# A change to a kernel

A Trainium2 kernel in raw Bass. Each change is traced through the code before it is run; then its result is given, and at the end why.

## The inputs

The reference program's inputs, by name, type and shape:

~~~text
x: float32 [8, 256, 512]
ctx_2048: float32 [8, 256, 512]
L0_xattn_ssm_kernel: float32 [32, 512]
L0_xattn_D: float32 [32]
L0_ffn_gate_up_packed: int32 [2816, 64]
L0_ffn_gate_up_scales: float16 [4, 2816]
L0_ffn_down_packed: int32 [512, 176]
L0_ffn_down_scales: float16 [11, 512]
~~~

## The kernel

This version passes the check below. Parts that the changes do not touch are left out, as marked.

~~~python
from contextlib import ExitStack
import concourse.bass as bass
from concourse import mybir
F32 = mybir.dt.float32
F16 = mybir.dt.float16
I32 = mybir.dt.int32
ALU = mybir.AluOpType
ACT = mybir.ActivationFunctionType
AX = mybir.AxisListType
RMAX = bass.bass_isa.ReduceOp.max
P = 128
EXPONENT = 0x7F800000
TINY = 1e-30
TAP_BITS = 13
CTX_BITS = 6
XLN_BITS = 11
W_BITS = 11
CODE_BITS = 14
H_BITS = 10
LN_EPS = 1e-5
RMS_EPS = 1e-6
def over(ap, *dims):
    return bass.AP(ap.tensor, ap.offset, [ap.ap[0], *dims])
class Chain:
    def __init__(self, eng, sem):
        self.eng, self.sem, self.base, self.n = eng, sem, 0, 0
    def __call__(self, ins):
        self.n += 1
        ins.then_inc(self.sem, 1)
        self.eng.wait_ge(self.sem, self.base + self.n)
    def enter(self, turn, per_turn):
        self.start, self.per = self.n, per_turn
        self.base, self.n = turn * per_turn + self.start, 0
    def leave(self, turns):
        assert self.n == self.per, (self.n, self.per)
        self.base, self.n = 0, self.start + turns * self.per
def xattn_ffn(nc, x, ctx, ssm_kernel, D, gate_up_packed, gate_up_scales, down_packed, down_scales, out):
    B, HD, L = x.shape
    H = ssm_kernel.shape[0]
    CH = HD // H
    GROUPS = 4
    HG = H // GROUPS
    TOK = HG * CH * B
    NT = TOK // P
    LB = L // P
    HC = CH * B
    ROWS = 12
    HW = ROWS * B
    NP_ = 4 * HC + HC // 2
    I = gate_up_packed.shape[0] // 2
    IT = I // P
    OT = 2 * IT
    PAD = P + L
    WG = gate_up_packed.shape[1]
    WD = down_packed.shape[1]
# ... lines 56 to 59 left out
    with ExitStack() as stack:
        def sb(name, shape, dt):
            return stack.enter_context(nc.sbuf_tensor(name, shape, dt))
        def sem(name):
            return stack.enter_context(nc.semaphore(name))
        xt = sb("xt", [P, 2, NT, L], F32)
        ct = sb("ct", [P, NT, L], F32)
        qn = sb("qn", [P, NT, L], F32)
        cn = sb("cn", [P, NT, L], F32)
# ... lines 69 to 84 left out
        small = sb("small", [P, 16, 4], F32)
# ... lines 86 to 98 left out
        CHUNK = 2 * L
# ... lines 100 to 106 left out
        LATE = 6 * P
# ... lines 108 to 114 left out
        psA = stack.enter_context(nc.psum_tensor("psA", [P, 4, 512], F32))
        psF = stack.enter_context(nc.psum_tensor("psF", [P, 4, 512], F32))
        toe_dram = nc.dram_tensor("toe_scratch", [H, 2 * PAD], F16, kind="Internal").ap()
        pow_dram = nc.dram_tensor("pow_scratch", [H], F32, kind="Internal").ap()
# ... lines 119 to 132 left out
        scale_max = sem("scale_max")
        scale_all = sem("scale_all")
        scales_ready = sem("scales_ready")
        codes_ready = sem("codes_ready")
        whole_ready = sem("whole_ready")
        whi_ready = sem("whi_ready")
        wlo_ready = sem("wlo_ready")
        w_turned = sem("w_turned")
        bank_left = sem("bank_left")
        ctx_scaled = sem("ctx_scaled")
        q_scaled = sem("q_scaled")
        ctx_turned = sem("ctx_turned")
        ctx_placed = sem("ctx_placed")
        q_turned = sem("q_turned")
        q_placed = sem("q_placed")
        prod_done = sem("prod_done")
        kv_hi = sem("kv_hi")
        kv_lo = sem("kv_lo")
        conv_done = sem("conv_done")
# ... lines 152 to 158 left out
        xl_turned = sem("xl_turned")
        xl_placed = sem("xl_placed")
        gate_done = sem("gate_done")
        up_done = sem("up_done")
# ... lines 163 to 167 left out
        y_squared = sem("y_squared")
        result_ready = sem("result_ready")
        dve_link = sem("dve_link")
        pool_link = sem("pool_link")
        DOWN_BLOCKS = ((0, 6), (6, IT))
        chunks = [(False, t, range(t, min(t + 2, OT))) for t in range(0, OT, 2)] \
            + [(True, t, range(*b)) for t in range(4) for b in DOWN_BLOCKS]
        NCH = len(chunks)
        BEFORE = 3
        EARLY = BEFORE + HG + 2
        AFTER = dict(zip(range(EARLY, NCH), (0, 2, 3, 4, 5, 6)))
        assert len(AFTER) == NCH - EARLY == 6
        def banks_of(c):
            return 2 * ((c if c < EARLY else AFTER[c] + 1) % 2)
        def staged(c):
            if c >= EARLY:
                return late_codes, late_whole, late_hi, late_lo, late_signs
            return codes[c % 2], whole[c % 2], w_hi[c % 2], w_lo[c % 2], signs
        def split_views(c, whole_c, parts):
            down, t0, part = chunks[c]
            n = len(part) * (P if down else L)
            if not down:
                return [v[:, 0:n] for v in (whole_c, *parts)]
            return [whole_c[:, 0:n].rearrange("p (w j e) -> p w j e", j=4, e=2)] \
                + [v[:, 0:n].rearrange("p (w e j) -> p w j e", j=4, e=2) for v in parts]
        block = stack.enter_context(nc.Block())
        @block.sync
        def _(sp):
            sp.dma_start(taps, ssm_kernel).then_inc(taps_in, 16)
            sp.dma_start(cst[0:H, 0:1], D.rearrange("(h a) -> h a", a=1)).then_inc(taps_in, 16)
            def load(dst, src, g, s):
                for t in range(NT):
                    sp.dma_start(dst[:, t, :], src[bass.ds(g * NT + t, 1)].rearrange("o r b l -> (o r) b l"))\
                        .then_inc(s, 16)
            sp.dma_start(gs_rows, gate_up_scales.rearrange("g (t o) -> (g t) o", o=P)).then_inc(scales_in, 16)
            sp.dma_start(ds_rows, down_scales.rearrange("g (t o) -> (g t) o", o=P)).then_inc(scales_in, 16)
            load(ct, ctx_t, 0, ctx_in)
            load(xt[:, 0], x_t, 0, x_in)
            sp.wait_ge(taps_ready, 1)
# ... lines 207 to 211 left out
            def load_toeplitz(n, par):
                row = toe_dram[bass.ds(n, 1)]
                sp.dma_start(toe[:, par], bass.AP(row.tensor, row.offset + 1, [[1, P], [PAD, 2], [1, L]]))\
                    .then_inc(toe_in[par], 16)
# ... lines 216 to 218 left out
                load_toeplitz(s, s % 2)
                if s == 0:
                    sp.dma_start(packed_d[:, :, :], down_packed.rearrange("(t o) w -> o t w", o=P)).then_inc(down_in, 16)
            def turn(g, first):
                def load_x(t):
                    if not first:
                        sp.wait_ge(stored[t], 16 * g)
                    sp.dma_start(xt[:, bass.ds((g + 1) % 2, 1), t, :].rearrange("p a l -> p (a l)"),
                                 x_t[bass.ds((g + 1) * NT + t, 1)].rearrange("o r b l -> (o r) b l")).then_inc(x_in, 16)
                load_x(0)
                sp.wait_ge(xl_turned, 4 * g + 4)
                load(ct, ctx_t, g + 1, ctx_in)
                for t in range(1, NT):
                    load_x(t)
                for s in range(HG):
                    sp.wait_ge(conv_done, 8 * g + 7 + s)
                    load_toeplitz(8 * g + 8 + s, s % 2)
            turn(0, True)
            with sp.Fori(1, GROUPS - 1) as g:
                turn(g, False)
        @block.gpsimd
        def _(pool):
# ... lines 241 to 250 left out
            def head(n, s):
                if not isinstance(n, int) or n:
                    pool.wait_ge(kv_lo, n)
                k = kT[:, 0, s, 0:HC]
                nc.gpsimd.tensor_tensor(
                    over(prod[:, 0:1], [NP_, LB], [HC, 4], [1, HC]), over(k, [HG * HW, LB], [0, 4], [1, HC]),
                    over(k, [HG * HW, LB], [B, 4], [1, HC]), ALU.mult)
                nc.gpsimd.tensor_tensor(
                    over(prod[:, 4 * HC:4 * HC + 1], [NP_, LB], [1, HC // 2]), over(k, [HG * HW, LB], [1, HC // 2]),
                    over(kT[:, 0, s, HC // 2:HC], [HG * HW, LB], [1, HC // 2]), ALU.mult).then_inc(prod_done, 1)
            def shape(c, v):
                down, t0, part = chunks[c]
                n = len(part) * (P if down else L)
                return v[:, 0:n].rearrange("p (g k) -> p g k", k=P) if down else \
                    v[:, 0:n].rearrange("p (t g k) -> p t g k", g=4, k=P)
            def scale_weights(c):
                down, t0, part = chunks[c]
                pool.wait_ge(codes_ready, c + 1)
                if c == BEFORE + HG:
                    pool.wait_ge(whi_ready, c)
                if down:
                    at = 4 * OT + 4 * part[0] + t0
                    by = over(sc[:, at:at + 1], [4, len(part)], [0, P])
                else:
                    by = over(sc[:, t0:t0 + 1], [1, len(part)], [OT, 4], [0, P])
                if c >= 2:
                    pool.wait_ge(wlo_ready, c - 1 if c < EARLY else c)
                nc.gpsimd.tensor_tensor(shape(c, staged(c)[1]), shape(c, staged(c)[0]), by, ALU.mult)\
                    .then_inc(whole_ready, 1)
            def low_weights(c):
                w, hi, lo = split_views(c, staged(c)[1], staged(c)[2:4])
                pool.wait_ge(whi_ready, c + 1)
                if c >= 2:
                    pool.wait_ge(w_turned, 2 * c - (2 if c < EARLY else 0))
                nc.gpsimd.tensor_tensor(lo, w, hi, ALU.subtract).then_inc(wlo_ready, 1)
            def low_products(n, par):
                pool.wait_ge(kv_hi, n + 1)
                nc.gpsimd.tensor_tensor(kv[:, par, 1, :], prod[:, :], kv[:, par, 0, :], ALU.subtract).then_inc(kv_lo, 1)
# ... lines 289 to 329 left out
        def _(dve):
            link = Chain(dve, dve_link)
            V = nc.vector
            def col(i):
                return small[:, i, :]
            def rsqrt(v, r, a, hv):
                V.tensor_scalar(hv, v, -0.5, None, ALU.mult)
                link(V.tensor_scalar(r.bitcast(I32), v.bitcast(I32), -0.5, float(0x5F3759DF), ALU.mult, ALU.add))
                for _ in range(3):
                    if v.shape[1] == 1:
                        link(V.scalar_tensor_tensor(a, r, hv, r, ALU.mult, ALU.mult))
                    else:
                        link(V.tensor_tensor(a, r, r, ALU.mult))
                        link(V.tensor_tensor(a, a, hv, ALU.mult))
                    link(V.scalar_tensor_tensor(r, a, 1.5, r, ALU.add, ALU.mult))
            def power(dst, src):
                link(V.tensor_scalar(dst, src, TINY, None, ALU.max))
                link(V.tensor_scalar(dst.bitcast(I32), dst.bitcast(I32), EXPONENT, None, ALU.bitwise_and))
            dve.wait_ge(taps_in, 32)
            dve.wait_ge(zeroed, 1)
            tp = [cst[0:H, i:i + 1] for i in range(4)]
            link(V.tensor_tensor(taps[:, 0:1], taps[:, 0:1], tp[0], ALU.add))
            link(V.tensor_reduce(tp[1], taps, AX.X, ALU.max, apply_absolute_value=True))
            power(tp[1], tp[1])
            link(V.reciprocal(tp[2], tp[1]))
            link(V.tensor_scalar(tp[2], tp[2], 2.0 ** TAP_BITS, None, ALU.mult))
            link(V.tensor_scalar(tp[3], tp[1], 2.0 ** -(TAP_BITS + CTX_BITS), None, ALU.mult))
            link(V.tensor_scalar(taps, taps, tp[2], None, ALU.mult))
            link(V.tensor_copy(pads[:, 0, P:PAD], taps))
            V.tensor_tensor(pads[:, 1, P:PAD], taps, pads[:, 0, P:PAD], ALU.subtract).then_inc(taps_ready, 1)
            def ctx_powers(G):
                dve.wait_ge(ctx_in, 64 * G + 64)
                link(V.tensor_reduce(col(0), ct[:, :, :], AX.X, ALU.max, apply_absolute_value=True))
                power(col(1), col(0))
                link(V.reciprocal(col(2), col(1)))
                link(V.tensor_scalar(col(2), col(2), 2.0 ** CTX_BITS, None, ALU.mult))
            def scale_ctx(G, first):
                for t in range(NT):
                    if t == NT - 1 and not first:
                        dve.wait_ge(result_ready, 4 * G - 4)
                    src = ct[:, t, :].rearrange("p (n l) -> p n l", l=P)
                    dst = cn[:, t, :].rearrange("p (n l) -> p n l", l=P)[:, :, ::-1]
                    last = V.tensor_scalar(dst, src, col(2)[:, t:t + 1], None, ALU.mult)
                last.then_inc(ctx_scaled, 1)
            def moments():
                even, odd = stats[:, :, 1], stats[:, :, 4]
                V.tensor_tensor(col(12), even, odd, ALU.add)
                V.tensor_tensor(col(13), even, odd, ALU.subtract)
                link(V.tensor_tensor(col(4), stats[:, :, 2], stats[:, :, 5], ALU.add))
                V.tensor_scalar(col(12), col(12), 0.5, None, ALU.mult)
                V.tensor_tensor(col(13), col(13), col(13), ALU.mult)
                link(V.tensor_scalar(col(4), col(4), 1.0 / L, LN_EPS, ALU.mult, ALU.add))
                link(V.scalar_tensor_tensor(col(4), col(13), 0.25, col(4), ALU.mult, ALU.add))
                rsqrt(col(4), col(5), col(6), col(7))
            def prep_x(G, slot_x):
                dve.wait_ge(x_in, 64 * G + 64)
                for t in range(NT):
                    last = V.bn_stats(stats[:, t, :], slot_x(t))
                link(last)
                moments()
                link(V.tensor_tensor(col(5), col(5), col(1), ALU.mult))
                for t in range(NT):
                    last = V.tensor_scalar(qn[:, t, :], slot_x(t), col(12)[:, t:t + 1], col(5)[:, t:t + 1],
                                           ALU.subtract, ALU.mult)
                last.then_inc(q_scaled, 1)
            def back_powers(G):
                kg = kc[:, G:G + 1, :] if isinstance(G, int) else kc[:, bass.ds(G, 1), :]
                link(V.scalar_tensor_tensor(col(3), col(1), 2.0 ** -CTX_BITS, kg.rearrange("p a t -> p (a t)"),
                                            ALU.mult, ALU.mult))
            def split_low(n, par):
                dve.wait_ge(kv_hi, n + 1)
                V.tensor_tensor(kv[:, par, 1, :], prod[:, :], kv[:, par, 0, :], ALU.subtract).then_inc(kv_lo, 1)
            def terms(n, s, G):
                dve.wait_ge(conv_done, n + 1)
                if s == 0:
                    dve.wait_ge(q_placed, 4 * G + 4)
                yv, q = psA[:, 0, 0:1], qT[:, 0, s, 0:1]
                qd = qT[:, 0, s, B:B + 1]
                QS, ZS = HG * HW, 8 * HW
# ... lines 409 to 417 left out
            def sum_terms(n, s):
                dve.wait_ge(conv_used, n + 1)
                z8, tail = z[:, :, :, 0:HC], z[:, :, :, HC:HW]
                link(V.tensor_tensor(z8[:, :, 0:4], z8[:, :, 0:4], z8[:, :, 4:8], ALU.add))
                link(V.tensor_tensor(ze[:, :, :, :], tail[:, :, 4:6], tail[:, :, 6:8], ALU.add))
                link(V.tensor_tensor(z8[:, :, 0:2], z8[:, :, 0:2], z8[:, :, 2:4], ALU.add))
                link(V.tensor_tensor(ze[:, :, 0, :], ze[:, :, 0, :], ze[:, :, 1, :], ALU.add))
                a = aT[:, :, s * HC:(s + 1) * HC]
                link(V.tensor_tensor(a, z8[:, :, 0], z8[:, :, 1], ALU.add))
                V.tensor_tensor(a[:, :, 0:HC // 2], a[:, :, 0:HC // 2], ze[:, :, 0, :], ALU.add)\
                    .then_inc(head_summed, 1)
            def post(G, slot_x, between=None):
                for t in range(NT):
                    dve.wait_ge(back_turned, 4 * G + t + 1)
                    if t:
                        dve.wait_ge(x2_ready, 4 * G + t)
                    V.scalar_tensor_tensor(slot_x(t), psA[:, t, :], col(3)[:, t:t + 1], slot_x(t),
                                           ALU.mult, ALU.add).then_inc(x2_ready, 1)
                    if t:
                        V.bn_stats(stats[:, t - 1, :], slot_x(t - 1))
                dve.wait_ge(x2_ready, 4 * G + 4)
                V.memset(col(14), 0.0)
                link(V.bn_stats(stats[:, NT - 1, :], slot_x(NT - 1)))
                if between:
                    between()
                moments()
                link(V.tensor_scalar(col(5), col(5), 2.0 ** XLN_BITS, None, ALU.mult))
                for t in range(NT):
                    V.tensor_scalar(xf[:, t, :].rearrange("p (w j e) -> p w j e", j=4, e=2),
                                    slot_x(t).rearrange("p (w e j) -> p w j e", j=4, e=2),
                                    col(12)[:, t:t + 1], col(5)[:, t:t + 1],
                                    ALU.subtract, ALU.mult).then_inc(xf_ready, 1)
                for t in range(NT):
                    dve.wait_ge(xh_ready, 4 * G + t + 1)
                    V.tensor_tensor(xl[:, t, :], xf[:, t, :], xh[:, t, :], ALU.subtract).then_inc(xl_ready, 1)
            def scales_max():
                dve.wait_ge(scales_turned, 2)
                link(V.tensor_copy(sc[:, :], psF[:, 0, :].bitcast(F16)[:, 0:4 * OT + 4 * IT]))
                V.tensor_reduce(cst[:, 4:5], sc[:, 0:4 * OT], AX.X, ALU.max, apply_absolute_value=True)
                V.tensor_reduce(cst[:, 5:6], sc[:, 4 * OT:], AX.X, ALU.max,
                                apply_absolute_value=True).then_inc(scale_max, 1)
            def scales():
                dve.wait_ge(scale_all, 1)
                power(cst[:, 8:10], cst[:, 6:8])
                link(V.reciprocal(cst[:, 10:12], cst[:, 8:10]))
                big = 2.0 ** (CODE_BITS + W_BITS)
                V.tensor_scalar(sc[:, 0:4 * OT], sc[:, 0:4 * OT], cst[:, 10:11], big, ALU.mult, ALU.mult)
                V.tensor_scalar(sc[:, 4 * OT:], sc[:, 4 * OT:], cst[:, 11:12], big, ALU.mult, ALU.mult)\
                    .then_inc(scales_ready, 1)
                link(V.tensor_scalar(cst[:, 12:13], cst[:, 8:9], 2.0 ** -(XLN_BITS + W_BITS), None, ALU.mult))
                link(V.tensor_scalar(cst[:, 13:14], cst[:, 10:11], 2.0 ** -(XLN_BITS + W_BITS + H_BITS), None, ALU.mult))
                link(V.tensor_tensor(cst[:, 14:15], cst[:, 10:11], cst[:, 10:11], ALU.mult))
                link(V.tensor_tensor(cst[:, 14:15], cst[:, 14:15], cst[:, 11:12], ALU.mult))
                link(V.tensor_scalar(cst[:, 14:15], cst[:, 14:15], 2.0 ** (W_BITS - H_BITS), None, ALU.mult))
                link(V.tensor_tensor(cst[:, 15:16], cst[:, 14:15], cst[:, 14:15], ALU.mult))
                link(V.tensor_scalar(cst[:, 15:16], cst[:, 15:16], RMS_EPS, TINY ** -1, ALU.mult, ALU.min))
            def unpack(c):
                down, t0, part = chunks[c]
                if c >= EARLY:
                    dve.wait_ge(w_turned, 2 * c)
                elif c >= 2:
                    dve.wait_ge(whole_ready, c - 1)
                if down:
                    words = len(part) * P // 8
# ... lines 482 to 487 left out
                if c:
                    dve.wait_ge(codes_ready, c)
                for j in range(4):
                    shift = 9 - 4 * j
                    op = ALU.logical_shift_left if shift > 0 else ALU.logical_shift_right
                    V.tensor_scalar(c32[:, j, :], src, abs(shift), 0x0E000E00, op, ALU.bitwise_and)
                    last = V.tensor_scalar(sign[:, j, :], src, 12 - 4 * j, -0x7FFF8000,
                                           ALU.logical_shift_left, ALU.bitwise_and)
                link(last)
                V.tensor_tensor(c32, c32, sign, ALU.bitwise_or).then_inc(codes_ready, 1)
            def gated(N, p):
                par = p % 2
                dve.wait_ge(up_done, N + 1)
                dve.wait_ge(silu_done, N + 1)
                V.scalar_tensor_tensor(sg[:, par, :], psF[:, 2 * par + 1, :], cst[:, 13:14], sg[:, par, :],
                                       ALU.mult, ALU.mult).then_inc(h_ready, 1)
            def gated_low(N, p):
                dve.wait_ge(h_hi, N + 1)
                V.tensor_tensor(hT[:, p, 1, :], sg[:, p % 2, :], hT[:, p, 0, :], ALU.subtract).then_inc(h_lo, 1)
            def finish(g, t, slot_x):
                dve.wait_ge(y_squared, 4 * g + t + 1)
                v, r, a, hv = (col(i)[:, t:t + 1] for i in (8, 9, 10, 11))
                link(V.tensor_scalar(v, ss[:, t:t + 1], 1.0 / L, cst[:, 15:16], ALU.mult, ALU.add))
                rsqrt(v, r, a, hv)
                V.scalar_tensor_tensor(slot_x(t), y[:, t, :], r, slot_x(t), ALU.mult, ALU.add)\
                    .then_inc(result_ready, 1)
            def first_slot(t):
                return xt[:, 0, t, :]
            scales_max()
            ctx_powers(0)
            scale_ctx(0, True)
            prep_x(0, first_slot)
            scales()
            dve.wait_ge(gu_in, 16)
            unpack(0)
            split_low(0, 0)
            unpack(1)
            dve.wait_ge(pow_in, 16)
            for e in range(2):
                rows = slice(64 * e, 64 * e + 64)
# ... lines 528 to 530 left out
            unpack(2)
            dve.wait_ge(zeroed, 2)
            for s in range(HG):
                terms(s, s, 0)
                unpack(BEFORE + s)
                sum_terms(s, s)
            dve.wait_ge(down_in, 16)
            for c in range(BEFORE + HG, EARLY):
                unpack(c)
            post(0, first_slot)
            unpack(EARLY)
            def slot(g):
                if isinstance(g, int):
                    return lambda t: xt[:, g % 2, t, :]
                return lambda t: xt[:, bass.ds(g % 2, 1), t, :].rearrange("p a l -> p (a l)")
            def gate_up(g, first):
                N, n = IT * g, HG * (g + 1)
                scale_ctx(g + 1, first)
                gated(N, 0)
                gated_low(N, 0)
                if first:
                    unpack(EARLY + 1)
                prep_x(g + 1, slot(g + 1))
                gated(N + 1, 1)
                if not first:
                    split_low(n, 0)
                back_powers(g + 1)
                gated_low(N + 1, 1)
                gated(N + 2, 2)
                for s in range(HG):
                    if first and EARLY + 2 + s < NCH:
                        unpack(EARLY + 2 + s)
                    if first:
                        gated_low(N + s + 2, s + 2)
                    terms(n + s, s, g + 1)
                    if not first:
                        if s + 1 < HG:
                            split_low(n + s + 1, (s + 1) % 2)
                        gated_low(N + s + 2, s + 2)
                    sum_terms(n + s, s)
                    gated(N + s + 3, s + 3)
                gated_low(N + IT - 1, IT - 1)
            def down(g, more):
                post(g + 1, slot(g + 1), lambda: finish(g, 0, slot(g)))
                finish(g, 1, slot(g))
                finish(g, 2, slot(g))
                if more:
                    ctx_powers(g + 2)
                finish(g, 3, slot(g))
            ctx_powers(1)
            gate_up(0, True)
            with dve.Fori(1, GROUPS - 1) as g:
                link.enter(g - 1, LINKS)
                down(g - 1, True)
                gate_up(g, False)
                link.leave(GROUPS - 2)
# ... lines 587 to 591 left out
            for t in range(NT):
                finish(last, t, slot(last))
        @block.scalar
        def _(act):
            S = nc.scalar
            def copy(dst, src):
                return S.activation(dst, src, ACT.Copy)
            def turn_in(dst, turned, placed, G):
                for b in range(LB):
                    act.wait_ge(turned, 4 * G + b + 1)
                    src = psA[:, b, :].rearrange("p (h c) -> p h c", h=HG)
                    copy(dst[:, b, :, 0:HC], src)
                    copy(dst[:, b, :, HC:HW], src[:, :, 0:HC // 2]).then_inc(placed, 1)
            def split_high(n, par):
                act.wait_ge(prod_done, n + 1)
                if not isinstance(n, int) or n >= 2:
                    act.wait_ge(conv_done, n - 1)
                copy(kv[:, par, 0, :], prod[:, :]).then_inc(kv_hi, 1)
            def silu(N, p):
                par = p % 2
                act.wait_ge(gate_done, N + 1)
                if p >= 2:
                    act.wait_ge(h_lo, N - 1)
                S.activation(sg[:, par, :], psF[:, 2 * par, :], ACT.Silu, scale=cst[:, 12:13]).then_inc(silu_done, 1)
            def high(N, p):
                act.wait_ge(h_ready, N + 1)
                copy(hT[:, p, 0, :], sg[:, p % 2, :]).then_inc(h_hi, 1)
            def rows_high(G):
                for t in range(NT):
                    act.wait_ge(xf_ready, 4 * G + t + 1)
                    copy(xh[:, t, :], xf[:, t, :]).then_inc(xh_ready, 1)
            def rows_in(G):
                for b in range(LB):
                    act.wait_ge(xl_turned, 4 * G + b + 1)
                    copy(xlT[:, :, b, :], psA[:, b, :].bitcast(F16).rearrange("p (s t) -> p s t", s=2))\
                        .then_inc(xl_placed, 1)
            UNIT_BANK = [2, 3, 0, 1]
            def take_y(g, t):
                act.wait_ge(y_done, 4 * g + t + 1)
                copy(y[:, t, :], psF[:, UNIT_BANK[t], :]).then_inc(bank_left, 1)
                act.wait_ge(bank_left, 2 * NCH + 4 * g + t + 1)
                S.activation(junk[:, :], y[:, t, :], ACT.Square, accum_out=ss[:, t:t + 1]).then_inc(y_squared, 1)
            def store(g, t, src):
                act.wait_ge(result_ready, 4 * g + t + 1)
                act.dma_start(out_t[bass.ds(g * NT + t, 1)].rearrange("o r b l -> (o r) b l"), src).then_inc(stored[t], 16)
            def high_weights(c):
                w, hi = split_views(c, staged(c)[1], (staged(c)[2],))
                act.wait_ge(whole_ready, c + 1)
                if c >= 2:
                    act.wait_ge(w_turned, 2 * c - (2 if c < EARLY else 0))
                copy(hi, w).then_inc(whi_ready, 1)
            def place(c):
                down, t0, part = chunks[c]
                for i in range(2):
                    act.wait_ge(w_turned, 2 * c + i + 1)
                    bank = psF[:, banks_of(c) + i, :].bitcast(F16)
                    if down:
                        copy(wd[:, i, part[0]:part[-1] + 1, t0 * P:(t0 + 1) * P],
                             bank[:, 0:len(part) * P].rearrange("p (b o) -> p b o", o=P)).then_inc(bank_left, 1)
                    else:
                        n = len(part) * P
                        copy(wgu[:, :, 2 * i:2 * i + 2, t0 * P:t0 * P + n],
                             bank[:, 0:4 * n].rearrange("p (s k o) -> p s k o", s=2, k=2)).then_inc(bank_left, 1)
            def scale_weights(c):
                down, t0, part = chunks[c]
                act.wait_ge(codes_ready, c + 1)
                act.wait_ge(wlo_ready, c - 1)
                for i, t in enumerate(part):
                    for k in range(4):
                        block = slice(i * L + k * P, i * L + (k + 1) * P)
                        last = S.activation(staged(c)[1][:, block], staged(c)[0][:, block], ACT.Copy,
                                            scale=sc[:, k * OT + t:k * OT + t + 1])
                last.then_inc(whole_ready, 1)
            turn_in(kT, ctx_turned, ctx_placed, 0)
            split_high(0, 0)
            turn_in(qT, q_turned, q_placed, 0)
            high_weights(0)
            high_weights(1)
            place(0)
            split_high(1, 1)
            high_weights(2)
            for s in range(HG):
                c = BEFORE + s
                place(c - 2)
                scale_weights(c)
                high_weights(c)
                if s + 2 < HG:
                    split_high(s + 2, s % 2)
            place(BEFORE + HG - 2)
            for c in range(BEFORE + HG, EARLY):
                high_weights(c)
                place(c - 1)
            place(EARLY - 1)
            rows_high(0)
            rows_in(0)
            high_weights(EARLY)
            def slot(g, t):
                if isinstance(g, int):
                    return xt[:, g % 2, t, :]
                return xt[:, bass.ds(g % 2, 1), t, :].rearrange("p a l -> p (a l)")
            def gate_up(g, first):
                N, n = IT * g, HG * (g + 1)
                silu(N, 0)
                high(N, 0)
                if first:
                    place(EARLY)
                turn_in(kT, ctx_turned, ctx_placed, g + 1)
                silu(N + 1, 1)
                split_high(n, 0)
                high(N + 1, 1)
                if first:
                    high_weights(EARLY + 1)
                silu(N + 2, 2)
                high(N + 2, 2)
                if first:
                    place(EARLY + 1)
                turn_in(qT, q_turned, q_placed, g + 1)
                if not first:
                    split_high(n + 1, 1)
                for s in range(HG):
                    c = EARLY + 2 + s
                    if first:
                        if s + 1 < HG:
                            split_high(n + s + 1, (s + 1) % 2)
                        if c < NCH:
                            high_weights(c)
                        silu(N + 3 + s, 3 + s)
                    else:
                        silu(N + 3 + s, 3 + s)
                        if s + 2 < HG:
                            split_high(n + s + 2, s % 2)
                    high(N + 3 + s, 3 + s)
                    if first and c < NCH:
                        place(c)
            def down(g):
                take_y(g, 0)
                take_y(g, 1)
                store(g, 0, slot(g, 0))
                rows_high(g + 1)
                take_y(g, 2)
                rows_in(g + 1)
                store(g, 1, slot(g, 1))
                store(g, 2, slot(g, 2))
                take_y(g, 3)
                store(g, 3, slot(g, 3))
            gate_up(0, True)
            with act.Fori(1, GROUPS - 1) as g:
                down(g - 1)
                gate_up(g, False)
            last = GROUPS - 1
            down(last - 1)
            for p in range(IT):
                silu(IT * last + p, p)
                high(IT * last + p, p)
            for t in range(NT):
                take_y(last, t)
                if t:
                    store(last, t - 1, slot(last, t - 1))
            store(last, NT - 1, slot(last, NT - 1))
            act.wait_ge(scratch_stored, 32)
            for t in range(NT):
                act.wait_ge(stored[t], 16 * GROUPS)
        @block.tensor
        def _(pe):
            T = nc.tensor
            def turn_rows(src, G, ready, turned, placed_need):
                pe.wait_ge(ready, G + 1)
                for b in range(LB):
                    if placed_need is not None:
                        pe.wait_ge(placed_need[0], placed_need[1](b))
                    for t in range(NT):
                        last = T.transpose(psA[:, b, t * P:(t + 1) * P], src[:, t, b * P:(b + 1) * P], ident[:, :])
                    last.then_inc(turned, 1)
            def convolve(n, s, G):
                par = s % 2
                pe.wait_ge(toe_in[par], 8 * n + 16 - 8 * par)
                pe.wait_ge(kv_lo, n + 1)
                if s:
                    pe.wait_ge(conv_used, n)
                for l in range(LB):
                    if s == 0:
                        pe.wait_ge(q_placed, 4 * G + l + 1)
                    for m in range(l + 1):
                        for i, (a, b) in enumerate(((0, 0), (1, 0), (0, 1))):
                            last = T.matmul(psA[:, l, 0:NP_], toe[:, par, a, (l - m) * P:(l - m + 1) * P],
                                            kv[:, par, b, m * NP_:(m + 1) * NP_],
                                            start=(m == 0 and i == 0), stop=(m == l and i == 2))
                last.then_inc(conv_done, 1)
            def turn_back(G):
                pe.wait_ge(head_summed, 8 * G + 8)
                for t in range(NT):
                    for b in range(LB):
                        last = T.transpose(psA[:, t, b * P:(b + 1) * P], aT[:, b, t * P:(t + 1) * P], ident[:, :])
                    last.then_inc(back_turned, 1)
            def turn_split(G):
                pe.wait_ge(x2_ready, 4 * G + 4)
                pe.wait_ge(xl_ready, 4 * G + 4)
                for b in range(LB):
                    bank = psA[:, b, :].bitcast(F16)
                    for s, src in enumerate((xh, xl)):
                        for t in range(NT):
                            last = T.transpose(bank[:, s * TOK + t * P:s * TOK + (t + 1) * P],
                                               src[:, t, b * P:(b + 1) * P], identh[:, :])
                    last.then_inc(xl_turned, 1)
            PARTS = ((0, 0), (1, 0), (0, 1))
            def pair(N, g, p):
                par = p % 2
                if p == 0:
                    pe.wait_ge(xl_placed, 4 * g + 4)
                    pe.wait_ge(bank_left, 2 * EARLY if isinstance(g, int) and g == 0 else 2 * NCH + 4 * g)
                elif p >= 2:
                    pe.wait_ge(h_ready, N - 1)
                if isinstance(g, int) and g == 0 and p and p - 1 in AFTER.values():
                    c = EARLY + sorted(AFTER.values()).index(p - 1)
                    pe.wait_ge(bank_left, 2 * c + 2)
                for which, done in ((0, gate_done), (1, up_done)):
                    c0 = which * I + p * P
                    for k in range(LB):
                        for i, (a, b) in enumerate(PARTS):
                            last = T.matmul(psF[:, 2 * par + which, :], wgu[:, a, k, c0:c0 + P], xlT[:, b, k, :],
                                            start=(k == 0 and i == 0), stop=(k == LB - 1 and i == 2))
                    last.then_inc(done, 1)
            UNIT_BANK = [2, 3, 0, 1]
            def unit(g, t):
                if t == 0:
                    pe.wait_ge(h_ready, 11 * g + 10)
                for p in range(IT):
                    if t == 0:
                        pe.wait_ge(h_lo, 11 * g + p + 1)
                    for i, (a, b) in enumerate(PARTS):
                        last = T.matmul(psF[:, UNIT_BANK[t], :], hT[:, p, b, t * P:(t + 1) * P], wd[:, a, p, :],
                                        start=(p == 0 and i == 0), stop=(p == IT - 1 and i == 2))
                last.then_inc(y_done, 1)
            def turn_weights(c):
                down, t0, part = chunks[c]
                pe.wait_ge(wlo_ready, c + 1)
                if c >= EARLY:
                    pe.wait_ge(bank_left, 2 * c)
                    if AFTER[c]:
                        pe.wait_ge(h_ready, AFTER[c])
                elif c >= 2:
                    pe.wait_ge(bank_left, 2 * c - 2)
                parts = staged(c)[2:4]
                for i in range(2):
# ... lines 836 to 847 left out
                    last.then_inc(w_turned, 1)
            pe.wait_ge(ident_made, 2)
            pe.wait_ge(scales_in, 32)
            scale_bank = psF[:, 0, :].bitcast(F16)
            T.transpose(scale_bank[:, 0:4 * OT], gs_rows, identh[0:4 * OT, 0:4 * OT]).then_inc(scales_turned, 1)
# ... lines 853 to 866 left out
            turn_split(0)
            def gate_up(g, first):
                pair(11 * g, g, 0)
                if first:
                    turn_weights(EARLY)
                turn_rows(cn, g + 1, ctx_scaled, ctx_turned, (xl_placed, lambda b: 4 * g + 4))
                pair(11 * g + 1, g, 1)
                pair(11 * g + 2, g, 2)
                if first:
                    turn_weights(EARLY + 1)
                turn_rows(qn, g + 1, q_scaled, q_turned, (ctx_placed, lambda b: 4 * g + 5 + b))
                for s in range(HG):
                    if first and s and EARLY + 1 + s < NCH:
                        turn_weights(EARLY + 1 + s)
                    convolve(8 * g + 8 + s, s, g + 1)
                    pair(11 * g + 3 + s, g, 3 + s)
            def down(g):
                unit(g, 0)
                turn_back(g + 1)
                unit(g, 1)
                unit(g, 2)
                turn_split(g + 1)
                unit(g, 3)
            gate_up(0, True)
            with pe.Fori(1, GROUPS - 1) as g:
                down(g - 1)
                gate_up(g, False)
            last_group = GROUPS - 1
            down(last_group - 1)
            for p in range(IT):
                pair(IT * last_group + p, last_group, p)
            for t in range(NT):
                unit(last_group, t)
LINKS = 108
_INS = ['x', 'ctx_2048', 'L0_xattn_ssm_kernel', 'L0_xattn_D', 'L0_ffn_gate_up_packed', 'L0_ffn_gate_up_scales',
        'L0_ffn_down_packed', 'L0_ffn_down_scales']
_OUTS = [((8, 256, 512), 'float32')]
def kernel(**inputs):
    import numpy as _np
    import concourse.bacc as _bacc
    from concourse import mybir as _mybir
    from concourse.bass_utils import run_bass_kernel_spmd as _run
    nc = _bacc.Bacc("TRN2", target_bir_lowering=False, num_devices=1)
    arrays, args = {}, []
    for name in _INS:
        a = _np.ascontiguousarray(inputs[name])
        arrays[f"in_{name}_dram"] = a
        args.append(nc.dram_tensor(f"in_{name}_dram", a.shape, _mybir.dt.from_np(a.dtype), kind="ExternalInput").ap())
    for i, (shape, dtype) in enumerate(_OUTS):
        dt = _mybir.dt.from_np(_np.dtype(dtype))
        args.append(nc.dram_tensor(f"out_{i}_dram", shape, dt, kind="ExternalOutput").ap())
# ... lines 918 to 921 left out
~~~

## The check

Each version is built for the chip and then run in the instruction-level simulator with its race detector on. The run must end, and the outputs must be finite and agree with the reference within bounds. A version can fail by a data race, a semaphore race, a deadlock, NaN or inf, wrong values, a read of memory that it has not written, or a refusal by the build. The simulator fills memory that was never written with NaN and refuses most reads of bytes that still belong to an earlier tile.

## Change 1, to the kernel above

~~~diff
--- before.py
+++ after.py
@@ -139,6 +139,7 @@
         wlo_ready = sem("wlo_ready")
         w_turned = sem("w_turned")
         bank_left = sem("bank_left")
+        ctx_powered = sem("ctx_powered")
         ctx_scaled = sem("ctx_scaled")
         q_scaled = sem("q_scaled")
         ctx_turned = sem("ctx_turned")
@@ -225,10 +226,9 @@
                         sp.wait_ge(stored[t], 16 * g)
                     sp.dma_start(xt[:, bass.ds((g + 1) % 2, 1), t, :].rearrange("p a l -> p (a l)"),
                                  x_t[bass.ds((g + 1) * NT + t, 1)].rearrange("o r b l -> (o r) b l")).then_inc(x_in, 16)
-                load_x(0)
                 sp.wait_ge(xl_turned, 4 * g + 4)
                 load(ct, ctx_t, g + 1, ctx_in)
-                for t in range(1, NT):
+                for t in range(NT):
                     load_x(t)
                 for s in range(HG):
                     sp.wait_ge(conv_done, 8 * g + 7 + s)
@@ -362,15 +362,7 @@
                 link(V.tensor_reduce(col(0), ct[:, :, :], AX.X, ALU.max, apply_absolute_value=True))
                 power(col(1), col(0))
                 link(V.reciprocal(col(2), col(1)))
-                link(V.tensor_scalar(col(2), col(2), 2.0 ** CTX_BITS, None, ALU.mult))
-            def scale_ctx(G, first):
-                for t in range(NT):
-                    if t == NT - 1 and not first:
-                        dve.wait_ge(result_ready, 4 * G - 4)
-                    src = ct[:, t, :].rearrange("p (n l) -> p n l", l=P)
-                    dst = cn[:, t, :].rearrange("p (n l) -> p n l", l=P)[:, :, ::-1]
-                    last = V.tensor_scalar(dst, src, col(2)[:, t:t + 1], None, ALU.mult)
-                last.then_inc(ctx_scaled, 1)
+                V.tensor_scalar(col(2), col(2), 2.0 ** CTX_BITS, None, ALU.mult).then_inc(ctx_powered, 1)
             def moments():
                 even, odd = stats[:, :, 1], stats[:, :, 4]
                 V.tensor_tensor(col(12), even, odd, ALU.add)
@@ -426,7 +418,7 @@
                 link(V.tensor_tensor(a, z8[:, :, 0], z8[:, :, 1], ALU.add))
                 V.tensor_tensor(a[:, :, 0:HC // 2], a[:, :, 0:HC // 2], ze[:, :, 0, :], ALU.add)\
                     .then_inc(head_summed, 1)
-            def post(G, slot_x, between=None):
+            def post(G, slot_x):
                 for t in range(NT):
                     dve.wait_ge(back_turned, 4 * G + t + 1)
                     if t:
@@ -438,8 +430,6 @@
                 dve.wait_ge(x2_ready, 4 * G + 4)
                 V.memset(col(14), 0.0)
                 link(V.bn_stats(stats[:, NT - 1, :], slot_x(NT - 1)))
-                if between:
-                    between()
                 moments()
                 link(V.tensor_scalar(col(5), col(5), 2.0 ** XLN_BITS, None, ALU.mult))
                 for t in range(NT):
@@ -515,7 +505,6 @@
                 return xt[:, 0, t, :]
             scales_max()
             ctx_powers(0)
-            scale_ctx(0, True)
             prep_x(0, first_slot)
             scales()
             dve.wait_ge(gu_in, 16)
@@ -545,7 +534,6 @@
                 return lambda t: xt[:, bass.ds(g % 2, 1), t, :].rearrange("p a l -> p (a l)")
             def gate_up(g, first):
                 N, n = IT * g, HG * (g + 1)
-                scale_ctx(g + 1, first)
                 gated(N, 0)
                 gated_low(N, 0)
                 if first:
@@ -571,7 +559,8 @@
                     gated(N + s + 3, s + 3)
                 gated_low(N + IT - 1, IT - 1)
             def down(g, more):
-                post(g + 1, slot(g + 1), lambda: finish(g, 0, slot(g)))
+                post(g + 1, slot(g + 1))
+                finish(g, 0, slot(g))
                 finish(g, 1, slot(g))
                 finish(g, 2, slot(g))
                 if more:
@@ -602,6 +591,15 @@
                     src = psA[:, b, :].rearrange("p (h c) -> p h c", h=HG)
                     copy(dst[:, b, :, 0:HC], src)
                     copy(dst[:, b, :, HC:HW], src[:, :, 0:HC // 2]).then_inc(placed, 1)
+            def scale_ctx(G):
+                act.wait_ge(ctx_powered, G + 1)
+                for t in range(NT):
+                    if t == NT - 1 and not isinstance(G, int):
+                        act.wait_ge(result_ready, 4 * G - 4)
+                    src = ct[:, t, :].rearrange("p (n l) -> p n l", l=P)
+                    dst = cn[:, t, :].rearrange("p (n l) -> p n l", l=P)[:, :, ::-1]
+                    last = S.activation(dst, src, ACT.Copy, scale=small[:, 2, t:t + 1])
+                last.then_inc(ctx_scaled, 1)
             def split_high(n, par):
                 act.wait_ge(prod_done, n + 1)
                 if not isinstance(n, int) or n >= 2:
@@ -662,6 +660,7 @@
                         last = S.activation(staged(c)[1][:, block], staged(c)[0][:, block], ACT.Copy,
                                             scale=sc[:, k * OT + t:k * OT + t + 1])
                 last.then_inc(whole_ready, 1)
+            scale_ctx(0)
             turn_in(kT, ctx_turned, ctx_placed, 0)
             split_high(0, 0)
             turn_in(qT, q_turned, q_placed, 0)
@@ -672,11 +671,11 @@
             high_weights(2)
             for s in range(HG):
                 c = BEFORE + s
-                place(c - 2)
                 scale_weights(c)
-                high_weights(c)
                 if s + 2 < HG:
                     split_high(s + 2, s % 2)
+                place(c - 2)
+                high_weights(c)
             place(BEFORE + HG - 2)
             for c in range(BEFORE + HG, EARLY):
                 high_weights(c)
@@ -691,6 +690,9 @@
                 return xt[:, bass.ds(g % 2, 1), t, :].rearrange("p a l -> p (a l)")
             def gate_up(g, first):
                 N, n = IT * g, HG * (g + 1)
+                scale_ctx(g + 1)
+                if not first:
+                    store(g - 1, 3, slot(g - 1, 3))
                 silu(N, 0)
                 high(N, 0)
                 if first:
@@ -702,10 +704,10 @@
                 if first:
                     high_weights(EARLY + 1)
                 silu(N + 2, 2)
-                high(N + 2, 2)
                 if first:
                     place(EARLY + 1)
                 turn_in(qT, q_turned, q_placed, g + 1)
+                high(N + 2, 2)
                 if not first:
                     split_high(n + 1, 1)
                 for s in range(HG):
@@ -726,20 +728,20 @@
             def down(g):
                 take_y(g, 0)
                 take_y(g, 1)
-                store(g, 0, slot(g, 0))
                 rows_high(g + 1)
                 take_y(g, 2)
                 rows_in(g + 1)
+                store(g, 0, slot(g, 0))
                 store(g, 1, slot(g, 1))
                 store(g, 2, slot(g, 2))
                 take_y(g, 3)
-                store(g, 3, slot(g, 3))
             gate_up(0, True)
             with act.Fori(1, GROUPS - 1) as g:
                 down(g - 1)
                 gate_up(g, False)
             last = GROUPS - 1
             down(last - 1)
+            store(last - 1, 3, slot(last - 1, 3))
             for p in range(IT):
                 silu(IT * last + p, p)
                 high(IT * last + p, p)
@@ -797,8 +799,7 @@
             def pair(N, g, p):
                 par = p % 2
                 if p == 0:
-                    pe.wait_ge(xl_placed, 4 * g + 4)
-                    pe.wait_ge(bank_left, 2 * EARLY if isinstance(g, int) and g == 0 else 2 * NCH + 4 * g)
+                    pe.wait_ge(bank_left, 2 * EARLY if isinstance(g, int) and g == 0 else 2 * NCH + 4 * g - 1)
                 elif p >= 2:
                     pe.wait_ge(h_ready, N - 1)
                 if isinstance(g, int) and g == 0 and p and p - 1 in AFTER.values():
@@ -806,7 +807,11 @@
                     pe.wait_ge(bank_left, 2 * c + 2)
                 for which, done in ((0, gate_done), (1, up_done)):
                     c0 = which * I + p * P
+                    if p == 0 and which and not (isinstance(g, int) and g == 0):
+                        pe.wait_ge(bank_left, 2 * NCH + 4 * g)
                     for k in range(LB):
+                        if p == 0 and not which:
+                            pe.wait_ge(xl_placed, 4 * g + k + 1)
                         for i, (a, b) in enumerate(PARTS):
                             last = T.matmul(psF[:, 2 * par + which, :], wgu[:, a, k, c0:c0 + P], xlT[:, b, k, :],
                                             start=(k == 0 and i == 0), stop=(k == LB - 1 and i == 2))
@@ -897,7 +902,7 @@
                 pair(IT * last_group + p, last_group, p)
             for t in range(NT):
                 unit(last_group, t)
-LINKS = 108
+LINKS = 107
 _INS = ['x', 'ctx_2048', 'L0_xattn_ssm_kernel', 'L0_xattn_D', 'L0_ffn_gate_up_packed', 'L0_ffn_gate_up_scales',
         'L0_ffn_down_packed', 'L0_ffn_down_scales']
 _OUTS = [((8, 256, 512), 'float32')]
~~~

### Trace

1. Hunks in order.
 - Semaphore `ctx_powered` is added.
 - SP: `load_x(0)` moves behind the `xl_turned` wait and `load(ct, ...)`.
 - DVE: the last op of `ctx_powers` increments `ctx_powered` instead of being linked. `scale_ctx` leaves DVE, with its wait `result_ready, 4 * G - 4`.
 - DVE `post` loses `between`; `finish(g, 0, ...)` now follows `post`.
 - ACT gains `scale_ctx` (reads `ct` and `small[:, 2]`, writes `cn`), called at the start and in each `gate_up`.
 - ACT's first-group loop becomes `scale_weights`, `split_high`, `place(c - 2)`, `high_weights(c)`.
 - ACT: `high(N + 2, 2)` moves behind `turn_in(qT, ...)`; `store(g, 0)` goes behind `rows_in`; `store(g, 3)` goes into the next `gate_up`, or behind the last `down`.
 - PE `pair` at p = 0: `xl_placed` is waited per k, and `bank_left` is split between banks 0 and 1.
 - `LINKS` goes from 108 to 107.

2. Does the `LINKS` count agree? The loop body calls `ctx_powers` once, through `down(g - 1, True)`. That call drops one link. `scale_ctx` had none, and `finish(g, 0)` still runs once in the body. 108 - 1 = 107, so the assertion in `leave` holds.

3. Is `col(2)` safe unlinked? The scale op still follows a linked reciprocal. Its reader is ACT, behind `act.wait_ge(ctx_powered, G + 1)`: values 1 for G = 0, 2 for G = 1, 4 for G = 3. The next DVE write of `col(2)` is in `ctx_powers(G + 1)`, behind `ctx_in`. That load is behind `xl_turned >= 4G + 4`, and PE reaches `turn_split(G)` only after `turn_rows(cn, G)` waited for `ctx_scaled >= G + 1`. Both write-after-read and write-after-write are ordered.

4. Can `ct` be overwritten while ACT reads it? Its new load has the same chain: `ctx_scaled`, then PE, then `xl_turned`, then SP. ACT's read of fresh data follows DVE's `ctx_in` wait through `ctx_powered`. Ordered at both ends.

5. Who still uses `cn` when ACT writes it? PE's last read ended with `ctx_turned`, which ACT's `turn_in(kT, ...)` waited for a group earlier. The old `result_ready` wait suggests storage shared with `y`; the declaration is left out. Should that be so, ACT at loop g has already waited for 4(g - 1) + 3 results in `store(g - 1, 2)`, covering t = 0 to 2. For t = 3, `4 * G - 4` with G = g + 1 gives 4g, the fourth result of group g - 1. `isinstance(G, int)` skips this only for G = 0 and 1, as `first` did. The condition is kept.

6. Is the ACT operand legal? The Trainium skill's ScalarE page allows a `[128,1]` per-partition scale and SBUF operands. `small[:, 2, t:t + 1]` has that form, as does the scale in `scale_weights`. The output walks the free dimension with step -1, a signed step within its partition. The scale is a power of two, so the fp32 product matches DVE's apart from range limits. No value changes.

7. Do the SP moves make a cycle? Loop g = 1: SP waits `xl_turned >= 8` and loads `ct` for group 2, then waits `stored[t] >= 16`. `stored[3]` comes from `store(0, 3)` in ACT's `gate_up(1)`, behind `scale_ctx(2)`. That needs `ctx_powered >= 3` and `result_ready >= 4`; DVE gives both in `down(0, True)`, and `ctx_powers(2)` needs only the `ct` load that SP has already issued. Then `load_x(3)` runs and `prep_x(2)` gets `x_in >= 192`. Loop g = 2 is the same with 32. After the loop `store(2, 3)` is issued explicitly, so each `stored[t]` reaches 64.

8. Does delaying `finish(g, 0)` block ACT? ACT's order is take 0, take 1, `rows_high`, take 2, `rows_in`, then store 0. `rows_high` and `rows_in` need only `post`, PE's `turn_back` and `turn_split`, none of which awaits `finish`. DVE finishes 0 to 2 need takes 0 to 2, all before the stores. Take 3 follows store 2, and DVE's finish 3 comes later still. No loop. In `post`, `moments` still follows the linked last `bn_stats`, and `finish` uses columns 8 to 11 only.

9. Does `pair` start on a bank still being read? At g = 1, bank 0 was written by unit 2; `take_y(0, 2)` raises `bank_left` to 2·NCH + 3, which is `2 * NCH + 4 * g - 1`. Bank 1 was written by unit 3, and its copy gives 2·NCH + 4, awaited before `which` = 1. At g = 3 the values are +11 and +12. Every increment is by ACT, in order. The PSUM page forbids two engines on one bank and quadrant; gate in bank 0 beside a read of bank 1 is separate.

10. Are all `xlT` bytes present? `rows_in` writes `xlT[:, :, b, :]` and increments; the gate pass reads block k after `4 * g + k + 1`. The up pass follows k = 3, at 4g + 4. `turn_rows(cn, ...)` keeps its own `xl_placed` wait before psA is reused.

11. Does `high(N + 2, 2)` come too late? `turn_in(qT)` needs `q_scaled` from `prep_x`, which DVE runs before `gated(N + 1)`, then PE's transposes behind pair 2. At g = 0 `place(EARLY + 1)` needs `turn_weights(EARLY + 1)`, whose h wait is 2 (`gated(1)`); part of that body is left out. Pair 2 awaits `h_ready` N + 1. None awaits `h_hi` N + 3, and DVE's `gated_low(N + 2)` comes after all of these. It closes.

12. Does the reordered first-group loop lock up? At s, c = s + 3. `scale_weights(c)` needs `wlo_ready` s + 2, hence `low_weights(s + 1)`, whose `whi_ready` s + 2 came an iteration earlier and whose `w_turned` is 2s, i.e. chunks up to s - 1. PE's turns of those await places already issued. `codes_ready` s + 4 follows DVE's `terms(s)`, so `conv_done` s + 1 is already met when `split_high(s + 2)` asks for it. PE therefore cannot put chunk s + 3 ahead of convolve s, in the old version either.

13. `split_high(s + 2)` also needs `prod_done` s + 3 from Pool's `head(s + 2)`. That awaits `kv_lo` s + 2, from Pool's `low_products(s + 1)`, which awaits `kv_hi` s + 2 from the earlier `split_high(s + 1)`. Pool's calling order is left out. An order with `low_weights(s + 3)` ahead of `head(s + 2)` would block, and no printed line shows one. `place(s + 1)` needs turn s + 1, fed by earlier chunks. Open to that extent, with no fault found.

14. Weighing: no printed line gives a fault. The riskiest new access is ACT's write of `cn` against DVE's late finish, closed by `act.wait_ge(result_ready, 4 * G - 4)` and the preceding stores. The early gate pass is closed by the -1 count of step 9. The remaining doubt is Pool's unseen order, which would show as a deadlock. The forecast is that the version passes.

Verdict before the run: it passes the check (chance of passing: 83 in 100).

### Result

The version passed the check.

## Why change 1 passed

A near version deadlocked:

~~~text
DeadlockException: Deadlock detected!
simulate(): machine quiescent with 44 timeline(s) still parked — deadlock:
  core 0 I-1410: parked on SemWait { wait: SyncWait { sync_type: semaphore, id: 143, ant_name: Some("xh_ready"), wait_mode: sem_ge_reg, wait_value: None, wait_reg: Some("DVE_tmp_1286") }, receive_overhead_ns: 7 }
  core 0 I-4541: parked on SemWait { wait: SyncWait { sync_type: semaphore, id: 144, ant_name: Some("xl_ready"), wait_mode: sem_ge_reg, wait_value: None, wait_reg: Some("PE_tmp_4537") }, receive_overhead_ns: 29 }
[cut]
~~~

From that version to this one:

~~~diff
--- before.py
+++ after.py
@@ -729,8 +729,8 @@
                 take_y(g, 0)
                 take_y(g, 1)
-                store(g, 0, slot(g, 0))
                 rows_high(g + 1)
                 take_y(g, 2)
                 rows_in(g + 1)
+                store(g, 0, slot(g, 0))
                 store(g, 1, slot(g, 1))
                 store(g, 2, slot(g, 2))
~~~

The easiest break is in `down`. On DVE, `finish(g, 0, slot(g))` now follows the whole of `post(g + 1, slot(g + 1))`, and the tail of `post` waits `dve.wait_ge(xh_ready, 4 * G + t + 1)`. Only ACT's `rows_high(g + 1)` raises `xh_ready`. `store(g, 0, ...)` waits `result_ready, 4 * g + 1`, which only that late `finish` supplies. So on ACT's in-order stream `rows_high(g + 1)` must precede `store(g, 0, ...)`. Here it does: the store stands behind `rows_in(g + 1)`.

The near version had the store ahead of `rows_high(g + 1)`. ACT then waits for `finish(g, 0)`, and DVE waits in `post` for `rows_high`. The message shows I-1410 parked on `xh_ready` with register `DVE_tmp_1286`, and I-4541 parked on `xl_ready` with `PE_tmp_4537`, which is PE in `turn_split`. ACT's own wait on `result_ready` lies in the cut part, so it is likely, not shown.

The kernel before the change kept the early store safely, because `between` ran `finish(g, 0)` before the `xh_ready` waits. The deciding rule comes from the code: each engine's stream meets its waits in written order, and no two streams may wait crosswise.

On a chip. No chip run of this version is shown, and a pass in the simulator leaves that open.

The trace in hindsight. The forecast was right. Step 8 decided it: it lists the store after `rows_in` and notes that the rows need only `post`, never `finish`. That is the order whose reverse deadlocked.

Step 12 is false in "came an iteration earlier": `high_weights(s + 1)` runs two iterations earlier (s = 3 needs chunk 4, issued at s = 1), or before the loop for s = 0 and 1.

Step 13 rested on Pool's left-out calling order; the run ended, so that order does not block in the simulator. Step 5's sharing of `cn` with `y` is a guess about a left-out declaration, and the waits it cites hold either way.

To carry over. When a producer such as `finish` is moved behind a block that waits on another engine, check that this other engine issues what the block needs before its own first wait on the moved result.
